# A change to a kernel

A Trainium2 kernel in raw Bass. Each change is traced through the code before it is run; then its result is given, and at the end why.

## The inputs

From the reference program:

~~~python
kernel_name = 'mk_pixart_seq_d2_seqx_r8_760e96'
~~~

The reference program's inputs, by name, type and shape:

~~~text
x: float32 [64, 128, 128]
cond_1024: float32 [64, 128]
ctx_1024: float32 [64, 77, 128]
mask_BxS2_bf1: bool [64, 77]
mask_SxS_bk0: bool [128, 128]
L0_xcond_adaLN_W: float32 [128, 1152]
L0_xcond_adaLN_b: float32 [1152]
L0_xcond_norm1_w: float32 [128]
L0_xcond_qkv_W: float32 [128, 384]
L0_xcond_attn_out_W: float32 [128, 128]
L0_xcond_normc_w: float32 [128]
L0_xcond_cq_W: float32 [128, 128]
L0_xcond_ck_W: float32 [128, 128]
L0_xcond_cv_W: float32 [128, 128]
L0_xcond_co_W: float32 [128, 128]
L0_xcond_norm2_w: float32 [128]
L0_xcond_mlp_W1: float32 [128, 512]
L0_xcond_mlp_b1: float32 [512]
L0_xcond_mlp_W2: float32 [512, 128]
L0_xcond_mlp_b2: float32 [128]
L1_xcond_Wq: float32 [128, 128]
L1_xcond_bq: float32 [128]
L1_xcond_Wkv: float32 [128, 256]
L1_xcond_bkv: float32 [256]
L1_xcond_Wp: float32 [128, 128]
L1_xcond_bp: float32 [128]
L1_xcond_Wss_q: float32 [128, 256]
L1_xcond_bss_q: float32 [256]
L1_xcond_Wss_kv: float32 [128, 256]
L1_xcond_bss_kv: float32 [256]
~~~

## The kernel

This version passes the check below. Parts that the changes do not touch are left out, as marked.

~~~python
from contextlib import ExitStack
import numpy as np
import concourse.bass as bass
from concourse import mybir
F32 = mybir.dt.float32
F32R = mybir.dt.float32r
BF16 = mybir.dt.bfloat16
U8 = mybir.dt.uint8
ALU = mybir.AluOpType
ACT = mybir.ActivationFunctionType
AX_X = mybir.AxisListType.X
B, S, D = 64, 128, 128
SC = 77
H, HD = 16, 8
G = 4
NG = B // G
NT, NC = G * S, G * SC
# ... lines 18 to 29 left out
def for_groups(eng, body):
    body(0, 0)
    with eng.Fori(0, (NG - 2) // 2) as t:
        body(2 * t + 1, 1)
        body(2 * t + 2, 0)
    body(NG - 1, 1)
class Core:
    pass
def is_first(i):
    return isinstance(i, int) and i == 0
def is_last(i):
    return isinstance(i, int) and i == NG - 1
def wait_past(eng, sem, value, i, behind=0):
    if isinstance(value, int) and value <= 0:
        return
    eng.wait_ge(sem, value)
def setup_phase(nc, c, ins, ctx):
# ... lines 47 to 51 left out
    made, masks, mask_ps = s("su_made"), s("su_masks"), s("su_mask_ps")
# ... lines 53 to 55 left out
    with nc.Block() as block:
        @block.sync
        def _(sp):
            def load(dst, src):
                sp.dma_start(dst, src).then_inc(loads, 16)
# ... lines 61 to 98 left out
        def _(dve):
            v = nc.vector
            v.memset(c.mean[:], 1.0 / D)
            v.memset(c.key_rows[:], 0.0)
            v.memset(c.eps[:], EPS)
            v.memset(c.vz[:], 0.0)
            v.memset(c.parts[:], 0.0)
            v.memset(c.nm[:], 0.0)
            v.memset(c.ones_z[:], 0.0).then_inc(steps, 1)
            dve.wait_ge(steps, 1)
            for hh in range(4):
                v.memset(c.ones_z[:, hh, HD * hh:HD * hh + HD], 1.0)
            dve.wait_ge(eyed, 7)
            v.tensor_scalar(c.centre[:], c.eye[:], -1.0 / D, None, ALU.add)
            v.tensor_copy(c.eye_bf[:], c.eye[:])
            v.tensor_copy(c.head_sel[:], c.pick[:].unsqueeze(2).broadcast_to([128, H, S]))
            dve.wait_ge(loads, n_loads[0])
            v.tensor_scalar(c.mask_nat[:], c.mask8[:], -1.0, BIG, ALU.add, ALU.mult).then_inc(masks, 1)
            v.tensor_scalar(c.key_rows[0:B, :], c.key8[0:B, :], -1.0, BIG, ALU.add, ALU.mult)
            v.tensor_scalar(c.cosq[:], c.cos[:], SCALE, None, ALU.mult)
            v.tensor_scalar(c.sinq[:], c.sin[:], SCALE, None, ALU.mult).then_inc(ready, 1)
            dve.wait_ge(psum_full, 1)
            v.tensor_copy(c.vec[:], c.ps_pj[1][:, 0:NVEC]).then_inc(cond_t, 1)
            v.tensor_copy(c.cond_t[:, 0, :], c.ps_pj[0][:, 0:B]).then_inc(cond_t, 1)
            dve.wait_ge(silu_e, 1)
            v.tensor_scalar(c.cond_t[:, 1, :], c.cond_t[:, 1, :], 1.0, None, ALU.add).then_inc(silu_d, 1)
            dve.wait_ge(silu_d, 1)
            v.reciprocal(c.cond_t[:, 1, :], c.cond_t[:, 1, :]).then_inc(silu_d, 1)
            dve.wait_ge(silu_d, 2)
            v.tensor_tensor(c.cond_t[:, 1, :], c.cond_t[:, 0, :], c.cond_t[:, 1, :], ALU.mult).then_inc(silu_d, 1)
            dve.wait_ge(mask_ps, 1)
            v.tensor_copy(c.mask_t[:], c.ps_mt16[:, 0:S])
            v.tensor_copy(c.key_bias[0:SC, :], c.ps_mt16[0:SC, S:S + B])
            for m in range(13):
                dve.wait_ge(made, m + 1)
                bias = c.vec[:, m:m + 1]
                v.tensor_scalar(c.mod[:, m, :], c.ps_pj[m % 2][:, 0:B], bias, None, ALU.add).then_inc(copied, 1)
            dve.wait_ge(copied, 13)
            for n, m in enumerate((1, 4, 7)):
                v.tensor_scalar(c.mod[:, m, :], c.mod[:, m, :], 1.0, vec("L0_xcond_norm%s_w" % "1c2"[n]), ALU.add, ALU.mult)
            v.tensor_scalar(c.mod[:, 9, :], c.mod[:, 9, :], 1.0, None, ALU.add)
            v.tensor_scalar(c.mod[:, 11, :], c.mod[:, 11, :], 1.0, None, ALU.add)
            dve.wait_ge(made, 14)
            v.tensor_scalar(c.bp[:], c.ps_pj[1][:, 0:1], vec("L1_xcond_bp"), None, ALU.add).then_inc(ready, 1)
        @block.scalar
        def _(act):
            a = nc.scalar
            act.wait_ge(loads, n_loads[0])
            for x in range(2):
                src = c.wqkv[:, D * x:D * x + D].rearrange("p (h t e) -> p h t e", t=2, e=4)
                dst = c.wrot[:, x, :].rearrange("p (h t e) -> p h t e", t=2, e=4)
                for t in range(2):
                    a.activation(dst[:, :, t, :], src[:, :, 1 - t, :], ACT.Copy)
            act.wait_ge(cond_t, 2)
            a.activation(c.cond_t[:, 1, :], c.cond_t[:, 0, :], ACT.Exp, scale=-1.0).then_inc(silu_e, 1)
        @block.tensor
        def _(pe):
            t = nc.tensor
            pe.wait_ge(loads, n_loads[0])
            pe.wait_ge(ready, 1)
            t.transpose(c.ps_pj[1][:, 0:NVEC], c.vec_rows[:], c.eye[0:NVEC, 0:NVEC])
            t.transpose(c.ps_pj[0][:, 0:B], c.cond[:], c.eye[0:B, 0:B]).then_inc(psum_full, 1)
            t.transpose(c.ps_mt16[:, 0:S], c.mask_nat[:], c.eye_bf[:])
            t.transpose(c.ps_mt16[0:SC, S:2 * S], c.key_rows[:], c.eye_bf[:]).then_inc(mask_ps, 1)
            pe.wait_ge(cond_t, 2)
            for m in range(13):
                if m == 9:
                    pe.wait_ge(silu_d, 3)
                if m >= 2:
                    pe.wait_ge(copied, m - 1)
                w = c.ada_w[:, D * m:D * m + D] if m < 9 else c.wss[:, (m - 9) // 2, D * ((m - 9) % 2):D * ((m - 9) % 2) + D]
                t.matmul(c.ps_pj[m % 2][:, 0:B], w, c.cond_t[:, 0 if m < 9 else 1, :],
                         start=True, stop=True).then_inc(made, 1)
            pe.wait_ge(copied, 12)
            t.matmul(c.ps_pj[1][:, 0:1], c.wp_in[:], vec("L1_xcond_bkv", 1), start=True, stop=True).then_inc(made, 1)
def load_phase(nc, c, x, ctx_in, ctx):
# ... lines 175 to 177 left out
    with nc.Block() as block:
        @block.sync
        def _(sp):
            def body(i, par):
                if not is_first(i) and not (isinstance(i, int) and i < 2):
                    sp.wait_ge(turned_c, i - 1)
                sp.dma_start(c.in_x[:, par], x[bass.ds(G * i, G)].rearrange("b s d -> s b d")).then_inc(came[par], 16)
                sp.dma_start(c.in_c[0:SC, par], ctx_in[bass.ds(G * i, G)].rearrange("b s d -> s b d")).then_inc(came[par], 16)
            body(0, 0)
            body(1, 1)
            with sp.Fori(1, NG // 2) as t:
                body(2 * t, 0)
                body(2 * t + 1, 1)
        def pairs(eng, body):
            body(0, 0, 0)
            body(1, 1, 0)
            with eng.Fori(1, NG // 2) as t:
# ... lines 195 to 197 left out
        def _(pe):
            def body(i, par, t):
                pe.wait_ge(came[par], 32 * (t + 1))
                if not isinstance(i, int):
                    pe.wait_ge(kept_x, i - 1)
                    pe.wait_ge(kept_c, i - 1)
                for b in range(G):
                    m = nc.tensor.transpose(c.ps_st[par][:, S * b:S * b + S], c.in_x[:, par, b, :], c.eye[:])
                m.then_inc(turned_x, 1)
                for b in range(G):
                    m = nc.tensor.transpose(c.ps_nat[par][:, SC * b:SC * b + SC], c.in_c[0:SC, par, b, :], c.eye[0:SC, 0:SC])
                m.then_inc(turned_c, 1)
            pairs(pe, body)
        @block.vector
        def _(dve):
            def body(i, par, t):
                dve.wait_ge(turned_x, i + 1)
                nc.vector.tensor_copy(c.xt[:, bass.ds(NT * i, NT)], c.ps_st[par][:]).then_inc(kept_x, 1)
            pairs(dve, body)
        @block.scalar
        def _(act):
            def body(i, par, t):
# ... lines 220 to 271 stand in the diff
    pj_full = s("_pj_full")
    pj_read_v = s("_pj_read_v")
    pj_read_a = s("_pj_read_a")
    turned = s("_turned")
    high, mid = s("_high"), s("_mid")
    rest, low = s("_rest"), s("_low")
# ... lines 278 to 282 left out
    max_split, max_turned, max_kept = s("_max_split"), s("_max_turned"), s("_max_kept")
    st_full, exped, pv_done = s("_st_full"), s("_exped"), s("_pv_done")
    inverted, out_ready = s("_inverted"), s("_out_ready")
    wo_full, added = s("_wo_full"), s("_added")
    NV = 4 if rotate else 2
    NP = NV + 1
    wk_cols = G * nk
    pitch = nk
    half = lambda hh: slice(64 * (hh % 2), 64 * (hh % 2) + 64)
    pair = lambda hh, g: 4 * (hh // 2) + g
    N_ADD = G if gate is not None else 1
    small = lambda i: isinstance(i, int)
    src_of = {"q": (c.ht, NT), "k": (kv_src, wk_cols), "v": (kv_src, wk_cols)}
    uses = ([("q", wq, 0), ("q", c.wrot[:, 0, :], 1), ("k", wk, 0), ("k", c.wrot[:, 1, :], 1)] if rotate
            else [("q", wq, 0), ("k", wk, 0)])
    with nc.Block() as block:
# ... lines 299 to 319 stand in the diff
                    m = t.matmul(bank[:, 0:width], w, src[:, bass.ds(width * i, width)], start=True, stop=True)
                else:
                    pe.wait_ge(kv_here, i + 1)
                    for b in range(G):
                        m = t.matmul(bank[0:nk, D * b:D * b + D], c.kv_now[:, nk * b:nk * b + nk], wv,
                                     start=b == 0, stop=b == G - 1, skip_group_check=True)
                m.then_inc(pj_full, 1)
            def scores(i, par, j, hh):
                step = G * i + j
                if j == 0 and hh == 0:
                    pe.wait_ge(stacked[par], 256 * (pair_no(i, par) + 1))
                if not (small(step) and 4 * step + hh < 2):
                    pe.wait_ge(maxed, 4 * step + hh - 1)
                bank = c.ps_nat[hh % 2]
                kept = bank[:, 0:4 * pitch].rearrange("p (g k) -> p g k", g=4)[:, :, 0:nk]
                for g in range(4):
                    m = t.matmul(bank[:, pitch * g:pitch * g + pitch], c.qst[half(hh), par, pair(hh, g), S * j:S * j + S],
                                 c.kst[half(hh), par, pair(hh, g), nk * j:nk * j + pitch],
                                 start=g == 0, stop=g == 3, skip_group_check=True)
                if pair_mask:
                    m = t.matmul(kept, c.eye_bf[:], c.mask_nat[:].unsqueeze(1).broadcast_to([128, 4, nk]),
                                 start=False, stop=True, skip_group_check=True)
                if key_mask:
                    m = t.matmul(kept, c.eye_bf[:, bass.ds(G * i + j, 1)].broadcast_to([128, S]),
# ... lines 344 to 355 stand in the diff
                    pe.wait_ge(exped, 4 * step + hh - 1)
                bank = c.ps_st[hh % 2]
                rows = half(hh)
                for g in range(4):
                    t.matmul(bank[0:nk, S * g:S * g + S], c.kst[rows, par, pair(hh, g), nk * j:nk * j + nk],
                             c.qst[rows, par, pair(hh, g), S * j:S * j + S], start=g == 0, stop=False, skip_group_check=True)
                if pair_mask:
                    t.matmul(bank[0:nk, :], c.eye_bf[:], c.mask_t[:].unsqueeze(1).broadcast_to([128, 4, S]),
                             start=False, stop=False, skip_group_check=True)
                if hh == 0:
                    pe.wait_ge(max_kept, step + 1)
                for g in range(4):
                    m = t.matmul(bank[0:nk, S * g:S * g + S], c.head_sel[rows, 4 * hh + g, 0:nk], c.mt[rows, j % 2, :],
                                 start=False, stop=g == 3, skip_group_check=True)
                m.then_inc(st_full, 1)
            def values(i, par, j, hh):
                step = G * i + j
# ... lines 373 to 392 stand in the diff
                        nxt = lambda hh, j=j: scores(i, par, j + 1, hh)
                    elif is_last(i):
                        nxt = lambda hh: None
# ... lines 396 to 416 stand in the diff
                project(0, 0, u)
            for hh in range(4):
                scores(0, 0, 0, hh)
            for_groups(pe, body)
            project_out(NG - 1, 1)
        @block.vector
        def _(dve):
            v = nc.vector
            def take(i, par, u):
# ... lines 426 to 432 stand in the diff
                if rotate:
                    table = ((c.cosq, c.sinq), (c.cos, c.sin))[x][half]
                    v.tensor_tensor(c.part[:, x, half, :].rearrange("p (r n) -> p r n", n=64),
                                    bank[:].rearrange("p (r n) -> p r n", n=64),
                                    table[:].unsqueeze(1).broadcast_to([128, 8, 64]), ALU.mult).then_inc(pj_read_v, 1)
                elif x == 0:
# ... lines 439 to 451 stand in the diff
                nm = c.nm[:].rearrange("p (r t h) -> p r t h", r=2, t=4)
                twice = lambda ap: ap.unsqueeze(1).broadcast_to([128, 2, H])
                v.tensor_copy(nm[:, :, 0, :], twice(c.negmax[:])).then_inc(max_split, 1)
                dve.wait_ge(max_split, 4 * step + 1)
                v.tensor_tensor(c.negrest[:], c.negmax[:], nm[:, 0, 0, :], ALU.subtract).then_inc(max_split, 1)
                dve.wait_ge(max_split, 4 * step + 2)
                v.tensor_copy(nm[:, :, 1, :], twice(c.negrest[:])).then_inc(max_split, 1)
                dve.wait_ge(max_split, 4 * step + 3)
                v.tensor_tensor(nm[:, :, 2, :], twice(c.negrest[:]), nm[:, :, 1, :], ALU.subtract).then_inc(max_split, 1)
            def double(i, x, which):
                width = NT if x == 0 else wk_cols
                slots = (HIGH if which == 0 else MID)[x]
                dve.wait_ge(high if which == 0 else mid, 2 * i + x + 1)
                for to in slots[1:]:
# ... lines 466 to 501 stand in the diff
            for u in range(NV):
                take(0, 0, u)
# ... lines 504 to 511 stand in the diff
            a = nc.scalar
            def split_high(i, par, x):
                width = NT if x == 0 else wk_cols
                act.wait_ge(turned if rotate else pj_read_v, 2 * i + x + 1)
                if not (small(i) and i < 1):
                    act.wait_ge(stacked[1 - par], 256 * pair_no(i - 1, 1 - par) + 128 * x + 128)
                a.activation(c.parts[:, x, HIGH[x][0], 0:width], c.whole[:, x, 0:width], ACT.Copy).then_inc(high, 1)
            def split_mid(i, x):
                width = NT if x == 0 else wk_cols
                act.wait_ge(rest, 2 * i + x + 1)
                a.activation(c.parts[:, x, MID[x][0], 0:width], c.whole[:, x, 0:width], ACT.Copy).then_inc(mid, 1)
            def take_values(i, par):
                act.wait_ge(pj_full, NP * i + NP)
# ... lines 525 to 531 stand in the diff
            def keep_max(step, j):
# ... lines 533 to 539 stand in the diff
                if not (small(step) and step < 1):
                    act.wait_ge(pv_done, 4 * (step - 1) + hh + 1)
                if key_mask and j == 0 and hh == 0:
                    act.wait_ge(biased, i + 1)
                bias = c.bias_now[0:nk, par, j:j + 1] if key_mask else 0.0
                a.activation(c.p[0:nk, hh, :], c.ps_st[hh % 2][0:nk, :], ACT.Exp, bias=bias).then_inc(exped, 1)
            def body(i, par):
                for j in range(G):
                    keep_max(G * i + j, j)
                    exponentials(i, par, j, 0)
                    exponentials(i, par, j, 1)
                    if not is_last(i):
                        if j == 0:
                            split_high(i + 1, 1 - par, 0)
                        if j == 1:
                            split_mid(i + 1, 0)
                            split_mid(i + 1, 1)
                        if j == 2:
                            take_values(i + 1, 1 - par)
                    exponentials(i, par, j, 2)
                    exponentials(i, par, j, 3)
                    if j == 0 and not is_last(i):
                        split_high(i + 1, 1 - par, 1)
# ... lines 563 to 567 left out
            for_groups(act, body)
        @block.gpsimd
        def _(pool):
            def body(i, par):
                if not (small(i) and i < 1):
                    pool.wait_ge(pj_full, NP * i)
                nc.gpsimd.tensor_copy(c.kv_now[:, 0:wk_cols], kv_src[:, bass.ds(wk_cols * i, wk_cols)]).then_inc(kv_here, 1)
                if rotate:
                    for x in range(2):
                        pool.wait_ge(pj_read_v, NV * i + 2 * x + 2)
                        if not (small(i) and i < 1):
                            pool.wait_ge(low, 2 * (i - 1) + x + 1)
                        nc.gpsimd.tensor_tensor(c.whole[:, x, :], c.part[:, x, 0, :], c.part[:, x, 1, :], ALU.add).then_inc(turned, 1)
                for x in range(2):
                    w = slice(0, NT if x == 0 else wk_cols)
                    pool.wait_ge(high, 2 * i + x + 1)
                    nc.gpsimd.tensor_tensor(c.whole[:, x, w], c.whole[:, x, w], c.parts[:, x, HIGH[x][0], w], ALU.subtract).then_inc(rest, 1)
                for x in range(2):
                    w = slice(0, NT if x == 0 else wk_cols)
                    pool.wait_ge(mid, 2 * i + x + 1)
                    nc.gpsimd.tensor_tensor(c.parts[:, x, LOW[x], w], c.whole[:, x, w], c.parts[:, x, MID[x][0], w], ALU.subtract).then_inc(low, 1)
# ... lines 589 to 591 left out
            def body(i, par):
                number = (lambda v: v) if small(i) else sp.snap
                split = [number(2 * i + 1), number(2 * i + 2)]
                copied = number(6 * i + 6)
                used = number(16 * (i - 1))
                for x in range(2):
                    width = NT if x == 0 else wk_cols
                    st = c.qst if x == 0 else c.kst
                    if x == 0:
                        if not (small(i) and i < 2):
                            sp.wait_ge(st_full, used)
                        sp.wait_ge(doubled, copied)
                    sp.wait_ge(low, split[x])
                    for t in range(H // 2):
                        sp.dma_start(st[:, par, t, 0:width], c.parts[16 * t:16 * t + 16, x, :, 0:width]).then_inc(stacked[par], 16)
# ... lines 607 to 611 left out
def mlp_phase(nc, c, ctx):
    s = lambda x: ctx.enter_context(nc.semaphore("mlp" + x))
    up_full, gelued, down_full, gated, added = s("_up_full"), s("_gelued"), s("_down_full"), s("_gated"), s("_added")
    NF = F // 128
    with nc.Block() as block:
        @block.tensor
        def _(pe):
            banks = [c.ps_nat[0], c.ps_nat[1], c.ps_st[0], c.ps_st[1]]
            def up(i, f):
                if not (isinstance(i, int) and i < 1):
                    pe.wait_ge(gelued, NF * (i - 1) + f + 1)
                nc.tensor.matmul(banks[f][:], c.w1[:, 128 * f:128 * f + 128], c.ht[:, bass.ds(NT * i, NT)], start=True, stop=True).then_inc(up_full, 1)
            def body(i, par):
                if not (isinstance(i, int) and i < 2):
                    pe.wait_ge(gated, G * (i - 1))
                for f in range(NF):
                    if not is_last(i):
                        up(i + 1, f)
                    pe.wait_ge(gelued, NF * i + f + 1)
                    m = nc.tensor.matmul(c.ps_pj[par][:], c.w2[:, f, :], c.hid[par][f], start=f == 0, stop=f == NF - 1)
                m.then_inc(down_full, 1)
# ... lines 633 to 636 left out
        def _(act):
            banks = [c.ps_nat[0], c.ps_nat[1], c.ps_st[0], c.ps_st[1]]
            def body(i, par):
                if not (isinstance(i, int) and i < 2):
                    act.wait_ge(down_full, i - 1)
                for f in range(NF):
                    act.wait_ge(up_full, NF * i + f + 1)
                    nc.scalar.activation(c.hid[par][f], banks[f][:], ACT.Gelu_apprx_tanh, bias=c.vec[:, c.vec_row["L0_xcond_mlp_b1"] + f:c.vec_row["L0_xcond_mlp_b1"] + f + 1]).then_inc(gelued, 1)
            for_groups(act, body)
        @block.vector
        def _(dve):
            def body(i, par):
                dve.wait_ge(down_full, i + 1)
                if not (isinstance(i, int) and i < 2):
                    dve.wait_ge(added, i - 1)
                for b in range(G):
                    nc.vector.tensor_scalar(c.xn[:, par, S * b:S * b + S], c.ps_pj[par][:, S * b:S * b + S], c.vec[:, c.vec_row["L0_xcond_mlp_b2"]:c.vec_row["L0_xcond_mlp_b2"] + 1],
                                            c.mod[:, 8, bass.ds(G * i + b, 1)], ALU.add, ALU.mult).then_inc(gated, 1)
            for_groups(dve, body)
        @block.gpsimd
        def _(pool):
            def body(i, par):
                pool.wait_ge(gated, G * (i + 1))
                xs = c.xt[:, bass.ds(NT * i, NT)]
                nc.gpsimd.tensor_tensor(xs, xs, c.xn[:, par, :], ALU.add).then_inc(added, 1)
            for_groups(pool, body)
def store_phase(nc, c, out, ctx):
# ... lines 664 to 666 left out
    with nc.Block() as block:
        @block.scalar
        def _(act):
            def body(i, par):
                if not (isinstance(i, int) and i < 2):
                    act.wait_ge(turned, i - 1)
                nc.scalar.activation(c.ot[:, par, :], c.xt[:, bass.ds(NT * i, NT)], ACT.Copy).then_inc(fetched, 1)
# ... lines 674 to 676 left out
            def body(i, par):
                pe.wait_ge(fetched, i + 1)
                if not (isinstance(i, int) and i < 2):
                    pe.wait_ge(copied, i - 1)
                for b in range(G):
                    m = nc.tensor.transpose(c.ps_st[par][:, S * b:S * b + S], c.ot[:, par, S * b:S * b + S], c.eye[:])
                m.then_inc(turned, 1)
            for_groups(pe, body)
        @block.vector
        def _(dve):
            def body(i, par):
                dve.wait_ge(turned, i + 1)
                if not (isinstance(i, int) and i < 2):
                    dve.wait_ge(stored[par], 16 * pair_no(i, par))
                nc.vector.tensor_copy(c.in_x[:, par].rearrange("p b d -> p (b d)"), c.ps_st[par][:]).then_inc(copied, 1)
            for_groups(dve, body)
        @block.sync
        def _(sp):
            def body(i, par):
                sp.wait_ge(copied, i + 1)
                sp.dma_start(out[bass.ds(G * i, G)].rearrange("b s d -> s b d"), c.in_x[:, par]).then_inc(stored[par], 16)
            for_groups(sp, body)
            sp.wait_ge(stored[0], 16 * NG // 2)
            sp.wait_ge(stored[1], 16 * NG // 2)
def two_layers(nc, ins, out):
    with ExitStack() as ctx:
        c = Core()
        def sb(name, shape, dt=F32):
            return ctx.enter_context(nc.sbuf_tensor(name, shape, dt))
# ... lines 706 to 724 left out
        c.mask_nat = sb("mask_nat", [S, S], BF16)
        c.mask_t = sb("mask_t", [S, S], BF16)
        c.key_bias = sb("key_bias", [128, B])
        c.bias_now = sb("bias_now", [128, 2, G])
        c.key_rows = sb("key_rows", [128, SC], BF16)
        c.eye = sb("eye", [128, 128])
        c.eye_bf = sb("eye_bf", [128, 128], BF16)
        c.pick = sb("pick", [128, H])
        c.head_sel = sb("head_sel", [128, H, S], BF16)
        c.mean = sb("mean", [D, D])
        c.centre = sb("centre", [D, D])
        c.eps = sb("eps", [128, 1])
        c.ones_z = sb("ones_z", [128, 4, 32])
        c.mod = sb("mod", [D, 13, B])
# ... lines 739 to 741 left out
        c.qst = sb("qst", [128, 2, H // 2, NT], BF16)
        c.kst = sb("kst", [128, 2, H // 2, NT], BF16)
        c.vz = sb("vz", [128, 2, G, 4, 160])
        c.p = sb("p", [128, 4, NT])
        c.kv_now = sb("kv_now", [D, NT])
        c.negmax = sb("negmax", [S, H])
        c.nm = sb("nm", [S, 128], BF16)
        c.negrest = sb("negrest", [S, H])
        c.mt = sb("mt", [128, 2, S], BF16)
        c.rden = sb("rden", [D, S])
        c.ot = sb("ot", [D, 2, NT])
        c.hid = [[c.part[:, 0, 0], c.part[:, 0, 1], c.part[:, 1, 0], c.part[:, 1, 1]],
                 [c.whole[:, 0], c.whole[:, 1], c.p[:, 2], c.p[:, 3]]]
        c.sq, c.sd, c.rs, c.xn = c.part[:, 0], c.part[:, 1], c.whole[:], c.p[:, 0:2]
# ... lines 756 to 759 left out
        c.wp_in = c.ht[:, 16 * D:17 * D]
        c.cond = c.ht[0:B, 17 * D:18 * D]
        c.cond_t = c.ht[:, 18 * D:19 * D].rearrange("p (a b) -> p a b", a=2)
        c.vec_rows = c.ht[0:NVEC, 19 * D:20 * D]
        ps = lambda name, dt=F32: ctx.enter_context(nc.psum_tensor(name, [128, 512], dt))
        c.vec_row = VEC_ROW
# ... lines 766 to 774 stand in the diff
        attention_phase(nc, c, "sa", ctx, nk=S, kv_src=c.ht, wq=c.wqkv[:, 0:D], wk=c.wqkv[:, D:2 * D], wv=c.wqkv[:, 2 * D:3 * D],
                        wo=c.w0[:, 0, :], rotate=True, pair_mask=True, gate=2)
        norm_phase(nc, c, "n2", c.xt, c.ht, S, 4, 3, ctx)
        attention_phase(nc, c, "ca", ctx, nk=SC, kv_src=c.ct, wq=c.w0[:, 1, :], wk=c.w0[:, 2, :], wv=c.w0[:, 3, :], wo=c.w0[:, 4, :],
                        q_bias=0.0, k_bias=0.0, key_mask=True, gate=5)
        norm_phase(nc, c, "n3", c.xt, c.ht, S, 7, 6, ctx)
        mlp_phase(nc, c, ctx)
        norm_phase(nc, c, "n4", c.xt, c.ht, S, 9, 10, ctx)
        norm_phase(nc, c, "n5", c.ct, c.ct, SC, 11, 12, ctx)
        attention_phase(nc, c, "xa", ctx, nk=SC, kv_src=c.ct, wq=c.wq[:], wk=c.wkv[:, 0:D], wv=c.wkv[:, D:2 * D], wo=c.wp[:],
                        q_bias=c.vec[:, VEC_ROW["L1_xcond_bq"]:VEC_ROW["L1_xcond_bq"] + 1],
                        k_bias=c.vec[:, VEC_ROW["L1_xcond_bkv"]:VEC_ROW["L1_xcond_bkv"] + 1], out_bias=c.bp[:, 0:1])
        store_phase(nc, c, out, ctx)
def rope_tables():
# ... lines 789 to 794 left out
    return np.ascontiguousarray(np.tile(cos.T, (H, 1))), np.ascontiguousarray(np.tile(sin.T, (H, 1)))
# ... lines 796 to 819 left out
~~~

## The check

Each version is built for the chip and then run in the instruction-level simulator with its race detector on. The run must end, and the outputs must be finite and agree with the reference within bounds. A version can fail by a data race, a semaphore race, a deadlock, NaN or inf, wrong values, a read of memory that it has not written, or a refusal by the build. The simulator fills memory that was never written with NaN and refuses most reads of bytes that still belong to an earlier tile.

## Change 1, to the kernel above

~~~diff
--- before.py
+++ after.py
@@ -220,52 +220,68 @@
                 act.wait_ge(turned_c, i + 1)
                 nc.scalar.activation(c.ct[:, bass.ds(NC * i, NC)], c.ps_nat[par][:, 0:NC], ACT.Copy).then_inc(kept_c, 1)
             pairs(act, body)
+def for_quads(eng, body):
+    for n in range(4):
+        body(n, n)
+    with eng.Fori(1, NG // 4 - 1) as t:
+        for n in range(4):
+            body(4 * t + n, n)
+    for n in range(4):
+        body(NG - 4 + n, n)
 def norm_phase(nc, c, name, src, dst, n, factor, shift, ctx):
     s = lambda x: ctx.enter_context(nc.semaphore(name + x))
-    centred, squared, varied, rooted, inverted, normed = (s("_centred"), s("_squared"), s("_varied"), s("_rooted"),
-                                                          s("_inverted"), s("_normed"))
+    centred, squared, varied, logged, rooted, normed = (s("_centred"), s("_squared"), s("_varied"), s("_logged"),
+                                                        s("_rooted"), s("_normed"))
     w = G * n
+    AHEAD = 3
+    banks = [c.ps_st[0], c.ps_st[1], c.ps_pj[0], c.ps_pj[1]]
+    early = lambda i, m: isinstance(i, int) and i < m
     with nc.Block() as block:
         @block.tensor
         def _(pe):
-            def centre(i, par):
-                if not (isinstance(i, int) and i < 2):
-                    pe.wait_ge(normed, i - 1)
-                nc.tensor.matmul(c.ps_st[par][:, 0:w], c.centre[:], src[:, bass.ds(w * i, w)], start=True, stop=True).then_inc(centred, 1)
-            def body(i, par):
-                if not is_last(i):
-                    centre(i + 1, 1 - par)
+            def centre(i, m):
+                if not early(i, 4):
+                    pe.wait_ge(normed, i - 3)
+                nc.tensor.matmul(banks[m][:, 0:w], c.centre[:], src[:, bass.ds(w * i, w)], start=True, stop=True).then_inc(centred, 1)
+            def body(i, m):
+                if not (isinstance(i, int) and i + AHEAD >= NG):
+                    centre(i + AHEAD, (m + AHEAD) % 4)
                 pe.wait_ge(squared, i + 1)
-                if not (isinstance(i, int) and i < 2):
-                    pe.wait_ge(rooted, i - 1)
-                nc.tensor.matmul(c.ps_nat[par][:, 0:w], c.mean[:], c.sq[:, par, 0:w], start=True, stop=True).then_inc(varied, 1)
-            centre(0, 0)
-            for_groups(pe, body)
+                if not early(i, 2):
+                    pe.wait_ge(logged, i - 1)
+                nc.tensor.matmul(c.ps_nat[m % 2][:, 0:w], c.mean[:], c.sq[:, m % 2, 0:w], start=True, stop=True).then_inc(varied, 1)
+            for i in range(AHEAD):
+                centre(i, i)
+            for_quads(pe, body)
         @block.scalar
         def _(act):
-            def body(i, par):
+            def square(i, m):
                 act.wait_ge(centred, i + 1)
-                if not (isinstance(i, int) and i < 2):
+                if not early(i, 2):
                     act.wait_ge(varied, i - 1)
-                nc.scalar.activation(c.sq[:, par, 0:w], c.ps_st[par][:, 0:w], ACT.Square).then_inc(squared, 1)
+                nc.scalar.activation(c.sq[:, m % 2, 0:w], banks[m][:, 0:w], ACT.Square).then_inc(squared, 1)
+            def body(i, m):
+                if not (isinstance(i, int) and i + 1 >= NG):
+                    square(i + 1, (m + 1) % 4)
                 act.wait_ge(varied, i + 1)
-                if not (isinstance(i, int) and i < 2):
-                    act.wait_ge(inverted, i - 1)
-                nc.scalar.activation(c.sd[:, par, 0:w], c.ps_nat[par][:, 0:w], ACT.Sqrt, bias=c.eps[:]).then_inc(rooted, 1)
-            for_groups(act, body)
+                nc.scalar.activation(c.sd[:, m % 2, 0:w], c.ps_nat[m % 2][:, 0:w], ACT.Ln, bias=c.eps[:]).then_inc(logged, 1)
+                act.wait_ge(logged, i + 1)
+                if not early(i, 2):
+                    act.wait_ge(normed, i - 1)
+                nc.scalar.activation(c.rs[:, m % 2, 0:w], c.sd[:, m % 2, 0:w], ACT.Exp, scale=-0.5).then_inc(rooted, 1)
+            square(0, 0)
+            for_quads(act, body)
         @block.vector
         def _(dve):
-            def body(i, par):
+            def body(i, m):
                 dve.wait_ge(rooted, i + 1)
-                nc.vector.reciprocal(c.rs[:, par, 0:w], c.sd[:, par, 0:w]).then_inc(inverted, 1)
-                dve.wait_ge(inverted, i + 1)
-                nc.vector.tensor_tensor(c.xn[:, par, 0:w], c.ps_st[par][:, 0:w], c.rs[:, par, 0:w], ALU.mult).then_inc(normed, 1)
+                nc.vector.tensor_tensor(c.xn[:, m % 2, 0:w], banks[m][:, 0:w], c.rs[:, m % 2, 0:w], ALU.mult).then_inc(normed, 1)
                 dve.wait_ge(normed, i + 1)
                 for b in range(G):
-                    nc.vector.tensor_scalar(dst[:, bass.ds(w * i + n * b, n)], c.xn[:, par, n * b:n * b + n],
+                    nc.vector.tensor_scalar(dst[:, bass.ds(w * i + n * b, n)], c.xn[:, m % 2, n * b:n * b + n],
                                             c.mod[:, factor, bass.ds(G * i + b, 1)], c.mod[:, shift, bass.ds(G * i + b, 1)],
                                             ALU.mult, ALU.add)
-            for_groups(dve, body)
+            for_quads(dve, body)
 def attention_phase(nc, c, name, ctx, *, nk, kv_src, wq, wk, wv, wo, rotate=False, q_bias=None,
                     k_bias=None, pair_mask=False, key_mask=False, gate=None, out_bias=None):
     s = lambda x: ctx.enter_context(nc.semaphore(name + x))
@@ -299,21 +315,15 @@
         @block.tensor
         def _(pe):
             t = nc.tensor
-            def bank_free(i, u, par):
-                v = u - 2
-                if v >= 0:
-                    group, use = i, v
-                else:
-                    group, use = i - 1, v + NP
-                if small(group) and group < 0:
-                    return
-                if use < NV:
-                    pe.wait_ge(pj_read_v, NV * group + use + 1)
-                else:
-                    pe.wait_ge(pj_read_a, group + 1)
             def project(i, par, u):
-                bank = c.ps_pj[(par * NP + u) % 2]
-                bank_free(i, u, par)
+                bank = c.ps_pj[u % 2]
+                if u >= 2:
+                    pe.wait_ge(pj_read_v, NV * i + u - 1)
+                elif not (small(i) and i < 1):
+                    if u == 0:
+                        pe.wait_ge(pj_read_a, i)
+                    else:
+                        pe.wait_ge(pj_read_v, NV * i)
                 if u < NV:
                     kind, w, _ = uses[u]
                     src, width = src_of[kind]
@@ -344,12 +354,11 @@
                                  c.key_rows[:].unsqueeze(1).broadcast_to([128, 4, nk]),
                                  start=False, stop=True, skip_group_check=True)
                 m.then_inc(nat_full, 1)
-            def turn_max(step):
+            def turn_max(step, j):
                 pe.wait_ge(max_split, 4 * step + 4)
-                if not (small(step) and step < 1):
-                    pe.wait_ge(max_kept, step)
-                    pe.wait_ge(out_ready, step)
-                t.transpose(c.ps_pomt[:, 256:320].bitcast(BF16), c.nm[:], c.eye_bf[:]).then_inc(max_turned, 1)
+                if not (small(step) and step < 2):
+                    pe.wait_ge(max_kept, step - 1)
+                t.transpose(c.ps_mt16[:, 512 * (j % 2):512 * (j % 2) + 128], c.nm[:], c.eye_bf[:]).then_inc(max_turned, 1)
             def scores_t(i, par, j, hh):
                 step = G * i + j
                 if not (small(step) and 4 * step + hh < 2):
@@ -373,20 +382,23 @@
                 pe.wait_ge(exped, 4 * step + hh + 1)
                 if hh == 0:
                     pe.wait_ge(pj_read_a, i + 1)
+                    if not (small(step) and step < 2):
+                        pe.wait_ge(out_ready, step - 1)
+                first = 2 * S * (j % 2)
                 for g in range(4):
-                    out = c.ps_pomt[32 * g:32 * g + 32, :]
-                    t.matmul(out[:, 0:S], c.vz[0:nk, par, j, g, 32 * hh:32 * hh + 32], c.p[0:nk, hh, S * g:S * g + S],
-                             start=hh == 0, stop=hh == 3, skip_group_check=True)
+                    t.matmul(c.ps_po[32 * g:32 * g + 32, first:first + S], c.vz[0:nk, par, j, g, 32 * hh:32 * hh + 32],
+                             c.p[0:nk, hh, S * g:S * g + S], start=hh == 0, stop=hh == 3, skip_group_check=True)
                 for g in range(4):
-                    out = c.ps_pomt[32 * g:32 * g + 32, :]
-                    m = t.matmul(out[:, S:2 * S], c.ones_z[0:nk, hh, :], c.p[0:nk, hh, S * g:S * g + S],
-                                 start=False, stop=hh == 3, skip_group_check=True)
+                    m = t.matmul(c.ps_po[32 * g:32 * g + 32, first + S:first + 2 * S], c.ones_z[0:nk, hh, :],
+                                 c.p[0:nk, hh, S * g:S * g + S], start=False, stop=hh == 3, skip_group_check=True)
                 m.then_inc(pv_done, 1)
             def project_out(i, par):
                 pe.wait_ge(out_ready, G * i + G)
-                if not (small(i) and i < 1):
+                if small(i) and i + 2 >= NG:
                     pe.wait_ge(added, N_ADD * i)
-                t.matmul(c.ps_wo[:], wo, c.ot[:, par, :], start=True, stop=True).then_inc(wo_full, 1)
+                else:
+                    pe.wait_ge(pj_read_v, NV * (i + 2) + NV)
+                t.matmul(c.ps_pj[1][:], wo, c.ot[:, par, :], start=True, stop=True).then_inc(wo_full, 1)
             def body(i, par):
                 for j in range(G):
                     if j < G - 1:
@@ -396,21 +408,23 @@
                     else:
                         nxt = lambda hh: scores(i + 1, 1 - par, 0, hh)
                     todo = [] if is_last(i) else {0: range(0, NV), 1: range(NV, NP), 2: (), 3: ()}[j]
+                    turn_max(G * i + j, j)
                     nxt(0)
                     nxt(1)
-                    turn_max(G * i + j)
-                    for u in todo:
-                        project(i + 1, 1 - par, u)
                     scores_t(i, par, j, 0)
                     nxt(2)
                     scores_t(i, par, j, 1)
+                    for u in todo[:2]:
+                        project(i + 1, 1 - par, u)
                     values(i, par, j, 0)
                     nxt(3)
                     scores_t(i, par, j, 2)
                     values(i, par, j, 1)
                     scores_t(i, par, j, 3)
+                    for u in todo[2:]:
+                        project(i + 1, 1 - par, u)
                     values(i, par, j, 2)
-                    if j == 0 and not is_first(i):
+                    if j == 2 and not is_first(i):
                         project_out(i - 1, 1 - par)
                     values(i, par, j, 3)
             for u in range(NP):
@@ -426,7 +440,7 @@
                 kind, _, half = uses[u]
                 width = src_of[kind][1]
                 x = 0 if kind == "q" else 1
-                bank = c.ps_pj[(par * NP + u) % 2]
+                bank = c.ps_pj[u % 2]
                 dve.wait_ge(pj_full, NP * i + u + 1)
                 if not (small(i) and i < 1):
                     dve.wait_ge(turned if rotate else low, 2 * (i - 1) + x + 1)
@@ -439,13 +453,14 @@
                     v.tensor_scalar(c.whole[:, x, 0:width], bank[:, 0:width], q_bias, SCALE, ALU.add, ALU.mult).then_inc(pj_read_v, 1)
                 else:
                     v.tensor_scalar(c.whole[:, x, 0:width], bank[:, 0:width], k_bias, None, ALU.add).then_inc(pj_read_v, 1)
-            def maxima(step, j):
-                for hh in range(4):
+            def maxima(step, chunks):
+                for hh in chunks:
                     dve.wait_ge(nat_full, 4 * step + hh + 1)
                     if hh == 0 and not (small(step) and step < 1):
                         dve.wait_ge(max_split, 4 * step)
                     v.tensor_reduce(c.negmax[:, 4 * hh:4 * hh + 4], c.ps_nat[hh % 2][:, 0:4 * pitch].rearrange("p (g k) -> p g k", g=4)[:, :, 0:nk],
                                     AX_X, ALU.max, negate=True).then_inc(maxed, 1)
+            def split_maxima(step):
                 dve.wait_ge(maxed, 4 * step + 4)
                 if not (small(step) and step < 1):
                     dve.wait_ge(max_turned, step)
@@ -466,36 +481,51 @@
                     v.tensor_copy(c.parts[:, x, to, 0:width], c.parts[:, x, slots[0], 0:width]).then_inc(doubled, 1)
             def normalise(i, par, j):
                 step = G * i + j
+                first = 2 * S * (j % 2)
                 dve.wait_ge(pv_done, 4 * step + 4)
-                v.reciprocal(c.rden[:], c.ps_pomt[:, S:2 * S]).then_inc(inverted, 1)
+                v.reciprocal(c.rden[:], c.ps_po[:, first + S:first + 2 * S]).then_inc(inverted, 1)
                 dve.wait_ge(inverted, step + 1)
                 if j == 0 and not (small(i) and i < 2):
                     dve.wait_ge(wo_full, i - 1)
-                v.tensor_tensor(c.ot[:, par, S * j:S * j + S], c.ps_pomt[:, 0:S], c.rden[:], ALU.mult).then_inc(out_ready, 1)
+                v.tensor_tensor(c.ot[:, par, S * j:S * j + S], c.ps_po[:, first:first + S], c.rden[:], ALU.mult).then_inc(out_ready, 1)
             def add_out(i):
                 dve.wait_ge(wo_full, i + 1)
                 if gate is None:
                     xs = c.xt[:, bass.ds(NT * i, NT)]
-                    v.scalar_tensor_tensor(out=xs, in0=c.ps_wo[:], scalar=out_bias, in1=xs, op0=ALU.add, op1=ALU.add).then_inc(added, 1)
+                    v.scalar_tensor_tensor(out=xs, in0=c.ps_pj[1][:], scalar=out_bias, in1=xs, op0=ALU.add, op1=ALU.add).then_inc(added, 1)
                 else:
                     for b in range(G):
                         xs = c.xt[:, bass.ds(NT * i + S * b, S)]
-                        v.scalar_tensor_tensor(out=xs, in0=c.ps_wo[:, S * b:S * b + S], scalar=c.mod[:, gate, bass.ds(G * i + b, 1)],
+                        v.scalar_tensor_tensor(out=xs, in0=c.ps_pj[1][:, S * b:S * b + S], scalar=c.mod[:, gate, bass.ds(G * i + b, 1)],
                                                in1=xs, op0=ALU.mult, op1=ALU.add).then_inc(added, 1)
             def body(i, par):
                 for j in range(G):
-                    if j == 0 and not is_last(i):
-                        for u in range(NV):
-                            take(i + 1, 1 - par, u)
-                    if j in (1, 2) and not is_last(i):
-                        double(i + 1, 0, j - 1)
-                        double(i + 1, 1, j - 1)
-                    if not (is_last(i) and j == G - 1):
-                        maxima(G * i + j + 1, j + 1)
-                    if j == 0 and not is_first(i):
+                    nxt = not (is_last(i) and j == G - 1)
+                    if nxt:
+                        maxima(G * i + j + 1, (0, 1))
+                    if j > 0:
+                        normalise(i, par, j - 1)
+                    elif not is_first(i):
+                        normalise(i - 1, 1 - par, G - 1)
+                    if nxt:
+                        maxima(G * i + j + 1, (2,))
+                    if not is_last(i):
+                        if j == 0:
+                            for u in range(2):
+                                take(i + 1, 1 - par, u)
+                    if nxt:
+                        maxima(G * i + j + 1, (3,))
+                        split_maxima(G * i + j + 1)
+                    if not is_last(i):
+                        if j == 0:
+                            for u in range(2, NV):
+                                take(i + 1, 1 - par, u)
+                        if j in (1, 2):
+                            double(i + 1, 0, j - 1)
+                            double(i + 1, 1, j - 1)
+                    if j == 2 and not is_first(i):
                         add_out(i - 1)
-                    normalise(i, par, j)
-                    if key_mask and j == 0 and not is_last(i):
+                    if key_mask and j == 1 and not is_last(i):
                         v.tensor_copy(c.bias_now[0:nk, 1 - par, :], c.key_bias[0:nk, bass.ds(G * (i + 1), G)]).then_inc(biased, 1)
             if key_mask:
                 v.tensor_copy(c.bias_now[0:nk, 0, :], c.key_bias[0:nk, 0:G]).then_inc(biased, 1)
@@ -504,8 +534,10 @@
             for which in range(2):
                 for x in range(2):
                     double(0, x, which)
-            maxima(0, 0)
+            maxima(0, range(4))
+            split_maxima(0)
             for_groups(dve, body)
+            normalise(NG - 1, 1, G - 1)
             add_out(NG - 1)
         @block.scalar
         def _(act):
@@ -525,7 +557,7 @@
                 if not (small(i) and i < 2):
                     act.wait_ge(pv_done, 16 * (i - 1))
                 for hh in range(4):
-                    src = c.ps_pj[(par * NP + NV) % 2][0:nk, :].rearrange("p (b t f) -> p b t f", b=G, t=H // 2)
+                    src = c.ps_pj[NV % 2][0:nk, :].rearrange("p (b t f) -> p b t f", b=G, t=H // 2)
                     m = a.activation(c.vz[0:nk, par, :, :, 40 * hh:40 * hh + HD],
                                      src[:, :, pair(hh, 0):pair(hh, 0) + 4, HD * (hh % 2):HD * (hh % 2) + HD], ACT.Copy)
                 m.then_inc(pj_read_a, 1)
@@ -533,7 +565,7 @@
                 act.wait_ge(max_turned, step + 1)
                 if not (small(step) and step < 2):
                     act.wait_ge(st_full, 4 * (step - 1))
-                a.activation(c.mt[:, j % 2, :], c.ps_pomt[:, 256:320].bitcast(BF16), ACT.Copy).then_inc(max_kept, 1)
+                a.activation(c.mt[:, j % 2, :], c.ps_mt16[:, 512 * (j % 2):512 * (j % 2) + 128], ACT.Copy).then_inc(max_kept, 1)
             def exponentials(i, par, j, hh):
                 step = G * i + j
                 act.wait_ge(st_full, 4 * step + hh + 1)
@@ -766,9 +798,9 @@
         c.ps_nat = [ps("ps_nat0"), ps("ps_nat1")]
         c.ps_st = [ps("ps_st0"), ps("ps_st1")]
         c.ps_pj = [ps("ps_pj0"), ps("ps_pj1")]
-        c.ps_pomt = ps("ps_pomt")
-        c.ps_wo = ps("ps_wo")
-        c.ps_mt16 = c.ps_wo[:].bitcast(BF16)
+        c.ps_po = ps("ps_po")
+        c.ps_mt = ps("ps_mt")
+        c.ps_mt16 = c.ps_mt[:].bitcast(BF16)
         setup_phase(nc, c, ins, ctx)
         load_phase(nc, c, ins["x"], ins["ctx_1024"], ctx)
         norm_phase(nc, c, "n1", c.xt, c.ht, S, 1, 0, ctx)
~~~

### Trace

1. The hunks, in order.
- `norm_phase`: four centre banks (`ps_st[0]`, `ps_st[1]`, `ps_pj[0]`, `ps_pj[1]`), `AHEAD = 3`, `for_quads`; Ln then Exp replace Sqrt and the reciprocal; `logged` replaces `inverted`.
- `project`: bank `ps_pj[u % 2]`; `bank_free` replaced by inline waits.
- `turn_max`: writes `ps_mt16` at bf16 column 0 or 512; waits `max_kept >= step - 1`; the `out_ready` wait goes.
- `values`: writes `ps_po` at fp32 column 0 or 256; waits `out_ready >= step - 1`.
- `project_out`: writes `ps_pj[1]`, new waits.
- PE `body`: reordered.
- `take`, `take_values`: banks follow `project`.
- `maxima` split in two; `normalise` delayed one step; `add_out` reads `ps_pj[1]` at j == 2; `bias_now` copy at j == 1.
- `keep_max`: reads the new `ps_mt16` half.
- Allocation: `ps_po`, `ps_mt` replace `ps_pomt`, `ps_wo`; still eight tensors of [128, 512] fp32, eight banks.

2. `for_quads` with NG = 16: groups 0 to 3 are static, `Fori(1, 3)` gives 4 to 11, then 12 to 15. The slot m equals i % 4 on every trip. `centre(i + 3)` runs for i = 0 to 12, so it reaches group 15.

3. Centre banks. `centre(4)` rewrites `banks[0]` and waits `normed >= 1`, the DVE read for group 0. That read follows `rooted >= 1`, which follows Ln 0, `varied >= 1` and `squared >= 1`, so the Square read of the bank is finished too. `centre(15)` waits `normed >= 12`, the read of group 11 in bank 3. ACT squares bank m + 1 while DVE reads bank m, which are different banks.

4. SBUF and `ps_nat` in the norm.
- `sq[m % 2]`: `square(2)` waits `varied >= 1`.
- `ps_nat[m % 2]`: mean 2 waits `logged >= 1`.
- `rs[m % 2]`: Exp 2 waits `normed >= 1`.
- `sd[0]`: Ln 2 rewrites what Exp 0 read. Ln 2 waits `varied >= 3`. Mean 2 stands behind `centre(5)` on PE, which waits `normed >= 2`, hence `rooted >= 2`. For i = 13 to 15 no `centre` precedes the mean. Ln 15 overwrites what Exp 13 read, but ACT itself waited `normed >= 13` before Exp 14, and that covers only Exp 12. What orders this write after the read is ACT's own wait `logged >= 15`: it waits for Ln 14, which stands behind Exp 13 on a ScalarE queue that the Trainium skill ("PSUM — Partial Sum Buffer") calls strict FIFO.
- Value: exp(-0.5 · ln(var + eps)) is the reciprocal root, finite because eps is added.

5. Can the norm hang? PE body 1 issues `centre(4)`, which needs `normed >= 1`. That needs mean 0, issued in body 0. ACT body 1 needs `centred >= 3`, given in the prologue. In general `centre(i + 3)` needs group i - 1, whose mean is already issued, so no cycle forms.

6. `ps_mt`, the new double buffer. bf16 column 512 is byte 1024. The halves are bytes 0 to 255 and 1024 to 1279 of one 2 KiB bank, over all 128 partitions.
- Write: `t.transpose(c.ps_mt16[:, 512 * (j % 2):...` after `max_split >= 4 * step + 4` and `max_kept >= step - 1`.
- Read: `keep_max` after `max_turned >= step + 1`.

Can `turn_max(1)` overlap `keep_max(0)`? It has no `max_kept` wait, since step < 2. But in step 0 PE runs `scores_t(0, 0, 0, 0)`, which holds `pe.wait_ge(max_kept, step + 1)`. So PE has seen `max_kept >= 1` before it reaches `turn_max(1)`. The same holds at steps 30 and 63. That printed wait keeps the two engines apart in this bank.

7. `ps_po`. Step s uses columns 0 to 255 for even j and 256 to 511 for odd j. Both ranges lie in one bank, and the loop over g covers all four quadrants.
- In the old code `turn_max(step)` waited `out_ready >= step` before any `values` of that step, so `normalise(step - 1)` had left the bank. That wait is removed.
- The new wait is `pe.wait_ge(out_ready, step - 1)`, which covers only `normalise(step - 2)`.

Does anything else order `normalise(s - 1)` against `values(s)`? The next step follows s = 1.

8. DVE body j = 1 runs `maxima(2, (0, 1))`, `normalise(0, 0, 0)`, `maxima(2, (2,))`, `maxima(2, (3,))`. PE step 1 runs `turn_max(1)`, `nxt(0)`, `nxt(1)`, `scores_t(..0)`, `nxt(2)`, `scores_t(..1)`, `project(1, 1, 4)` for "sa", then `values(0, 0, 1, 0)`.
- `nxt(2)` is `scores` for step 2, hh = 2, and waits `maxed >= 9`, chunk 0 of step 2. That chunk precedes the normalise.
- `values(..0)` waits `exped >= 5` and `pj_read_a >= 1`, with no `out_ready` wait because step < 2.
- The Exp behind `exped >= 5` waits on `st_full` and `pv_done`, both raised by PE.
- `project(1, 1, 4)` waits `pj_read_v >= 7`, raised in DVE body j = 0.
- `nxt(3)` waits `maxed >= 10`, chunk 1, still before the normalise.
- The first wait that passes the normalise is `max_split >= 12` in `turn_max(2)`, after all four `values` of step 1.

So PE writes columns 256 to 511 while DVE may read columns 0 to 255 of the same bank and quadrants. At step 30 the wait `out_ready >= 29` covers `normalise(28)` only, and at step 63 the gap is the same. The Trainium skill ("PSUM — Partial Sum Buffer") states that two engines on one bank and quadrant collide even on disjoint columns, and says to guard by bank, not by address. This is an unordered bank conflict, first present at step 1 of "sa".

9. Written-bits in `ps_po`. `start=hh == 0` clears the bits of the bank's quadrant, not the data. The other half's group closed at hh = 3 of the previous step. The `ones_z` matmuls find clear bits and overwrite. The arithmetic itself holds.

10. `ps_pj` in "sa" (NV = 4, NP = 5).
- `project(1, ·, 0)` waits `pj_read_a >= 1`, the value read from bank 0.
- u = 2 waits `pj_read_v >= 5`, take 0 of group 1.
- `project_out(0)` waits `pj_read_v >= 4 · 2 + 4 = 12`?  That is NV · (i + 2) + NV with i = 0, which means all takes of group 2.

11. Count those takes. The prologue gives 4 (group 0) and DVE body 0 gives 4 more (group 1, total 8). `project_out(0)` is issued in PE body 1 at j = 2. Group 2 is projected in PE body 1 at j = 0 and taken in DVE body 1 at j = 0, total 12. The wait is met. `project_out(13)` is static in body 14? `for_groups` makes bodies 1 to 14 dynamic, so i = 13 waits 64, the total for group 15, reached in body 14. Groups 14 and 15 take the `added` branch, at 56 and 60.

12. Does `project(i + 2, ·, 1)` overwrite `ps_pj[1]` before `add_out(i - 1)` reads it? It waits only `pj_read_v`. DVE issues `add_out` in body j = 2. Body j = 3 then runs `split_maxima`, and the `turn_max` of the next group waits on that `max_split` before the projection. The order comes through DVE's queue and a later increment. `add_out(0)` needs `wo_full >= 1`, and `project_out(0)` needs `out_ready >= 4`, raised in DVE body 1, j = 0. No cycle appears.

13. Weighing. The norm phase runs first and shows no fault. The counts in steps 10 to 12 close without a hang. The fault of step 8 is structural: no wait separates the PE writes from the DVE reads in the `ps_po` bank, on any step from 1 onward. The bytes are disjoint, so a detector that tracks only addresses would let the version pass. The check counts bank conflicts, so the forecast is a failure by a PSUM bank conflict early in "sa".

Verdict before the run: it fails with a data race (chance of passing: 22 in 100).

### Result

The version failed with a data race.

~~~text
PsumBankConflict: PSUM bank conflict (core 0): PE WRITE(ps_po) and the earlier DVE READ(ps_po) both use PSUM bank 6, partitions 0-31, and nothing orders them: the earlier instruction is DVE instruction #174 and engine PE is only synchronized with DVE instructions through #171.
Prior Instruction I-3090 : DVE TensorTensor wait:S[sa_inverted]>=1 out=[dt.float32@ot_set:[[1024, 128], [1, 128]]] in=[dt.float32@ps_po_set:[[512, 128], [1, 128]], dt.float32@rden_set:[[128, 128], [1, 128]]] op=AluOpType.mult  update:S[sa_out_ready]++1
Current Instruction I-1275 :  PE Matmult wait:S[sa_pj_read_a]>=1 out=[dt.float32@ps_po_set+256:[[512, 32], [1, 128]]] in=[dt.float32@p_set:[[2048, 128], [1, 128]], dt.float32@vz_set+640:[[5120, 128], [1, 32]]] start_tensor_calc=True stop_tensor_calc=False tile_size=(128, 32) tile_position=(0, 0) 
~~~

## Trying a fix

Steps 7 and 8 found this: DVE #174, the `normalise` multiply raising `sa_out_ready`, reads `ps_po` while PE writes offset 256 of bank 6, being ordered only through DVE #171. `values(step)` must wait for the previous step's `out_ready`, from step 1 on.

~~~diff
--- before.py
+++ after.py
@@ -383,6 +383,6 @@
                 if hh == 0:
                     pe.wait_ge(pj_read_a, i + 1)
-                    if not (small(step) and step < 2):
-                        pe.wait_ge(out_ready, step - 1)
+                    if not (small(step) and step < 1):
+                        pe.wait_ge(out_ready, step)
                 first = 2 * S * (j % 2)
                 for g in range(4):
~~~

`out_ready >= step` puts both reads of `normalise(step - 1)` before the first write of `values(step)`. The risk is a hang, but that normalise needs only earlier `pv_done` counts and chunks 0 and 1 of the next step's maxima, whose scores PE issues before `values`. `project_out` needs takes already issued, so no cycle forms. The halves of `ps_mt` stay ordered by `max_kept`. A later fault in "ca" or "xa" remains possible but unlikely. Chance of passing: 84 in 100.

The patched version passed the check.

The pass confirms that `out_ready >= step` orders `values` after `normalise(step - 1)` without a hang; the patched version was not run on a chip. The patch cures the fault and gives up the overlap of `values(step)` with `normalise(step - 1)`; with that wait, one column half would be enough. The forecast's "needs only" is too narrow: `normalise` at j == 0 also waits `wo_full >= i - 1` from group 2 on, raised by `project_out(i - 2)` in PE body i - 1. The last two `project_out` calls wait for `added`, not for takes.

## Why change 1 failed

The deciding rule comes from the Trainium skill, "PSUM — Partial Sum Buffer": two engines on one bank and quadrant collide even on disjoint columns. The passing kernel also shared one bank, `ps_pomt`, but there `turn_max` waited `out_ready >= step` ahead of every `values` of the step, and the change removed that wait. A chip would be harmed too, with status 1004 and wrong reads where the accesses overlap (not run).

The trace in hindsight. Steps 7 and 8 decided it. Step 3 is false in "ACT squares bank m + 1 while DVE reads bank m": `square(i + 1, ...)` stands before the Exp whose `rooted` the DVE read of group i waits for, so the Square that can overlap that read is the one of bank (m + 2) % 4, and at i = 12, where no `centre` stands before mean 13, also that of group 15 in bank 3. These are still different banks, so the step's conclusion holds. Step 13 goes too far in "on any step from 1 onward": at j == 0 of groups 1 to 14 in "sa", `project(i + 1, 1 - par, 2)` waits for take 0, which DVE issues after `normalise(step - 1)`, so there only the writes of hh 0 and 1 are unordered. The message settles the doubt of step 13: the detector tracks banks too, not addresses alone. The patched version keeps the norm phase and the `ps_pj` waits, so the checker accepts the waits of steps 4 and 12; on a chip, not run.

To carry over. When a PSUM buffer is double-buffered by column offset and the wait is relaxed by one step, check that the two halves lie in different banks or quadrants, or that another wait still orders the two engines, as `max_kept` does for the halves of `ps_mt`; columns 0 and 256 of a [128, 512] fp32 tensor share one bank.
